# A change to a kernel

A Trainium2 kernel in raw Bass. Each change is traced through the code before it is run; then its result is given, and at the end why.

## The inputs

The reference program's inputs, by name, type and shape:

~~~text
L0_attn_x: float32 [16, 512, 128]
L0_attn_sf_w: float32 [128, 128]
L0_attn_sf_b: float32 [128]
L0_attn_mask: float32 [128, 128]
L0_attn_wq: float32 [128, 128]
L0_attn_bq: float32 [128]
L0_attn_wk: float32 [128, 128]
L0_attn_bk: float32 [128]
L0_attn_wv: float32 [128, 128]
L0_attn_bv: float32 [128]
L0_attn_wo: float32 [128, 128]
L0_attn_bo: float32 [128]
L0_attn_ff1_w: float32 [512, 128]
L0_attn_ff1_b: float32 [512]
L0_attn_ff2_w: float32 [128, 512]
L0_attn_ff2_b: float32 [128]
L0_attn_g1: float32 [128]
L0_attn_b1: float32 [128]
L0_attn_g2: float32 [128]
L0_attn_b2: float32 [128]
L0_attn_g3: float32 [128]
L0_attn_b3: float32 [128]
L0_ffn_wg: float32 [32, 128]
L0_ffn_w1: float32 [32, 128, 128]
L0_ffn_w2: float32 [32, 128, 128]
L0_ffn_w3: float32 [32, 128, 128]
L0_ffn_sw1: float32 [128, 128]
L0_ffn_sw2: float32 [128, 128]
L0_ffn_sw3: float32 [128, 128]
~~~

## The kernel

This version passes the check below. Parts that the changes do not touch are left out, as marked.

~~~python
from contextlib import ExitStack
import concourse.bass as bass
from concourse import mybir
FP32 = mybir.dt.float32
BF16 = mybir.dt.bfloat16
I32 = mybir.dt.int32
U32 = mybir.dt.uint32
ALU = mybir.AluOpType
ACT = mybir.ActivationFunctionType
AX = mybir.AxisListType.X
P = 128
NB, SEQ, D = 16, 512, 128
TILES = SEQ // P
NH, DH = 16, 8
FFC = 4
NE, TOPK, GROUPS, TOPG = 32, 4, 8, 4
GE = NE // GROUPS
NTOK = NB * SEQ
CAP = int(1.25 * NTOK * TOPK / NE)
CT = CAP // P
W_AT, ID_AT = D, D + NE
ROW = D + NE + 1
SLOTS = 20
PARTS_Q = (0, 1, 2, 0, 1, 0)
PARTS_K = (0, 0, 0, 1, 1, 2)
NS = len(PARTS_Q)
LN_EPS, SUM_EPS = 1e-5, 1e-9
PE_AT = {"t1": -18, "sf": -15, "t2": -10, "q": -9, "k": -7, "v": -5, "pv": (3, 5, 6, 5), "by_token": 9, "ct": 27, "wo": 29, "t3": 35, "ff1": (36, 37, 37, 38), "ff2": (41, 41, 42, 42), "t4": 48, "logits": 52, "counts": 67}
ACT_AT = {"n1T": -18, "n2T": -10, "q_out": -9, "k_out": -7, "q_part2": -7, "k_part2": -6, "save": 6, "ctT": 28, "n3T": 35, "h1": (36, 37, 37, 38), "x2T": 48, "exp": 55}
DVE_AT = {"stats0": -23, "aggr0": -22, "norm0": -19, "x1": -15, "stats1": -14, "aggr1": -13, "norm1": -11, "v_out": -3, "den": 9, "rden": 10, "ctx": 11, "xm": 29, "stats2": 31, "aggr2": 32, "norm2": 34, "xf": 42, "stats3": 43, "aggr3": 45, "norm3": 47, "lg": 52, "group_max": 53, "group_top": 54, "group_idx": 55, "ex_sum": 56, "rz": 57, "group_eq": 56, "group_left": 57, "masked": 58, "top": 59, "top_idx": 60, "top_eq": 61, "sel": 64, "pos": 68, "weight_sum": 68, "over": 69, "rws": 70, "chosen": 71, "slots8": 72, "idx": 73}
POOL_AT = {"xsf": -23, "rstd0": -22, "rstd1": -12, "x1b": -8, "xfb": -8, "q_less1": -8, "k_less1": -6, "q_less2": -6, "k_less2": -5, "rstd2": 32, "xs": 31, "rstd3": 46, "exs": 54, "sw": 58, "wm": 67, "row": 71, "scatter": (73, 74, 74, 75, 77, 77, 78, 78, 78, 79, 80, 81, 82, 83, 84, 85)}
FAR = 65536.0
class Batch:
    def __init__(self, r, k, copies=2):
        self.r, self.k, self.copies = r, k, copies
        self.n = copies * r + k
        self.par = k % copies
        self.half = r + k // copies
    def shift(self, by):
        return Batch(self.r, self.k + by, self.copies)
    def live(self):
        return not isinstance(self.n, int) or 0 <= self.n < NB
def after(engine, semaphore, value):
    if isinstance(value, int) and value <= 0:
        return
    engine.wait_ge(semaphore, value)
def due(b, slot, at):
    sequence = b.shift(-(at // SLOTS))
    return sequence if at % SLOTS == slot and sequence.live() else None
def done_before(sequence, at, other):
    count = sequence.n - (other - at) // SLOTS
    return min(count, NB) if isinstance(count, int) else count
def run_sequences(engine, iteration):
    for b in range(-2, 6):
        iteration(Batch(0, b))
    with engine.Fori(3, NB // 2 - 1) as r:
        iteration(Batch(r, 0))
        iteration(Batch(r, 1))
    for b in range(NB - 2, NB + 4):
        iteration(Batch(0, b))
def build(nc, x, sfT, maskT, wqT, wkT, wvT, woT, ff1T, ff2T, sf_b, bq, bk, bv, bo, ff1_b, ff2_b,
# ... lines 62 to 64 left out
    slots = nc.dram_tensor("slots", [NE * CAP, ROW], FP32, kind="Internal").ap()
    slots_v = slots.rearrange("(e c p) r -> e p c r", p=P, c=CT)
    ysum = [nc.dram_tensor(f"ysum{i}", [NTOK + CAP, D], FP32, kind="Internal").ap() for i in range(2)]
    ysum_v = [y[0:NTOK, :].rearrange("(b t p) d -> b p t d", p=P, t=TILES) for y in ysum]
    z = nc.dram_tensor("z", [NTOK, D], FP32, kind="Internal").ap()
    z_v = z.rearrange("(b t p) d -> b p t d", p=P, t=TILES)
    xT = nc.dram_tensor("xT", [NB, D, SEQ], FP32, kind="Internal").ap()
    with ExitStack() as ctx:
        place = ctx
        def sb(name, shape, dt=FP32):
            return place.enter_context(nc.sbuf_tensor(name, shape, dt))
        def pair(name, shape, dt=FP32):
            return [sb(f"{name}_{i}", shape, dt) for i in range(2)]
        def sem(name):
            return ctx.enter_context(nc.semaphore(name))
        SFT, MASKT, SFW = sb("SFT", [P, D]), sb("MASKT", [P, D]), sb("SFW", [P, D])
        WQ, WK, WV, WO = sb("WQ", [P, D]), sb("WK", [P, D]), sb("WV", [P, D]), sb("WO", [P, D])
        FF1, FF2 = sb("FF1", [P, FFC * P]), sb("FF2", [P, FFC, D])
        WG = sb("WG", [P, NE])
        SW1, SW2, SW3 = sb("SW1", [P, D]), sb("SW2", [P, D]), sb("SW3", [P, D])
        SFB, BV, BO, FF2B = sb("SFB", [P, D]), sb("BV", [P, D]), sb("BO", [P, D]), sb("FF2B", [P, D])
        BQ, BK, BQS = sb("BQ", [P, 1]), sb("BK", [P, 1]), sb("BQS", [P, 1])
        G1, B1, G2, B2 = sb("G1", [P, 1]), sb("B1", [P, 1]), sb("G2", [P, 1]), sb("B2", [P, 1])
        G3, B3, FF1B = sb("G3", [P, 1]), sb("B3", [P, 1]), sb("FF1B", [P, FFC])
        IDENT = sb("IDENT", [P, P])
        CAUSAL = sb("CAUSAL", [P, 2 * P])
        EARLIER, ALLONE = sb("EARLIER", [P, P], BF16), sb("ALLONE", [P, P], BF16)
        NEGHALF, EPS, ZERO, STEP = (sb(n, [P, TILES]) for n in ("NEGHALF", "EPS", "ZERO", "STEP"))
        IOTA_I = sb("IOTA_I", [P, NE], I32)
        IOTA_E, SLOT0 = sb("IOTA_E", [P, NE]), sb("SLOT0", [P, NE])
        TOK_I, TOK = sb("TOK_I", [P, CT], I32), sb("TOK", [P, CT])
        FILL = sb("FILL", [P, CT, ROW])
        TICK, HOLD, POOL_HOLD = sb("TICK", [P, 1]), sb("HOLD", [P, 9]), sb("POOL_HOLD", [P, TILES])
        HOLDS = pair("HOLDS", [P, 1])
        seq_scope = ExitStack()
        place = seq_scope
        X, X1B, XFB = pair("X", [P, TILES, D]), pair("X1B", [P, TILES, D]), pair("XFB", [P, TILES, D])
        X1 = sb("X1", [P, TILES, D])
        XM = sb("XM", [P, TILES, D])
        XS = sb("XS", [P, TILES, D])
        NORM_C, NORM_D = sb("NORM_C", [P, TILES, D]), sb("NORM_D", [P, TILES, D])
        NORM = [NORM_C, NORM_C, NORM_D]
        NORMT_C, NORMT_D = sb("NORMT_C", [P, SEQ]), sb("NORMT_D", [P, SEQ])
        NORMT = [NORMT_C, NORMT_C, NORMT_D]
        STATS = [sb(f"STATS{i}", [P, TILES, 6]) for i in range(4)]
        MV = [sb(f"MV{i}", [P, TILES, 2]) for i in range(4)]
        VE = [sb(f"VE{i}", [P, TILES]) for i in range(4)]
        RSTD = [sb(f"RSTD{i}", [P, TILES]) for i in range(4)]
        QF, KF = sb("QF", [P, SEQ]), sb("KF", [P, SEQ])
        QP = [sb(f"QP{i}", [P, SEQ], BF16) for i in range(3)]
        KP = [sb(f"KP{i}", [P, SEQ], BF16) for i in range(3)]
        QS, KS = pair("QS", [P, NH, SEQ], BF16), pair("KS", [P, NH, SEQ], BF16)
        VONE = pair("VONE", [P, TILES, NH, DH + 1])
        ATT = pair("ATT", [P, 5, 2, 512])
        OSB = sb("OSB", [P, SEQ])
        DEN, RDEN = sb("DEN", [P, TILES, 4]), sb("RDEN", [P, TILES, 4])
        CTX, CTXT = sb("CTX", [P, TILES, D]), sb("CTXT", [P, SEQ])
        H1 = sb("H1", [P, FFC, SEQ])
        ROWS = pair("ROWS", [P, TILES, ROW])
        X2T = sb("X2T", [P, SEQ])
        LG, ML = sb("LG", [P, TILES, NE]), sb("ML", [P, TILES, NE])
        GM, GM8 = sb("GM", [P, TILES, GROUPS]), sb("GM8", [P, TILES, 8])
        GI, IX = sb("GI", [P, TILES, 8], U32), sb("IX", [P, TILES, 8], U32)
        RMAX, ZSUM, RZ = sb("RMAX", [P, TILES]), sb("ZSUM", [P, TILES]), sb("RZ", [P, TILES])
        NEG, LEFT = sb("NEG", [P, TILES * GROUPS, TOPG]), sb("LEFT", [P, TILES * GROUPS])
        M8 = sb("M8", [P, TILES, 8])
        EQE = sb("EQE", [P, TILES, NE, TOPK])
        SEL = sb("SEL", [P, TILES + 1, NE], BF16)
        EXS, EX, SW, WM = (sb(n, [P, TILES, NE]) for n in ("EXS", "EX", "SW", "WM"))
        WS, WSE, RWS = sb("WS", [P, TILES]), sb("WSE", [P, TILES]), sb("RWS", [P, TILES])
        POS, PB, OVER, PO, PV = (sb(n, [P, TILES, NE]) for n in ("POS", "PB", "OVER", "PO", "PV"))
        CARRY, TOTAL = sb("CARRY", [P, NE]), sb("TOTAL", [P, NE])
        D8 = sb("D8", [P, TILES, 8])
        IDX = pair("IDX", [P, TILES, TOPK], I32)
        SC = ctx.enter_context(nc.psum_tensor("SC", [P, 4, 512], FP32))
        O = ctx.enter_context(nc.psum_tensor("O", [P, 512], FP32))
        LA = ctx.enter_context(nc.psum_tensor("LA", [P, 512], FP32))
        LB = ctx.enter_context(nc.psum_tensor("LB", [P, 512], FP32))
        LC = ctx.enter_context(nc.psum_tensor("LC", [P, 512], FP32))
        const_in, filled = sem("const_in"), sem("filled")
# ... lines 145 to 149 left out
        tok_next = sem("tok_next")
        setup_pool, setup_dve, setup_act = sem("setup_pool"), sem("setup_dve"), sem("setup_act")
        second_zeroed = sem("second_zeroed")
        dve_slots = sem("dve_slots")
# ... lines 154 to 168 left out
        (x2_ready, t4_done, x2T_ready, logits_done, lg_ready, rmax_ready, exs_ready, ex_ready, rz_ready,
         sw_ready, sel_ready, wm_ready, counts_done, pos_ready, carry_ready, rws_ready, row_ready,
         idx_ready) = (sem(n) for n in (
            "x2_ready", "t4_done", "x2T_ready", "logits_done", "lg_ready", "rmax_ready", "exs_ready", "ex_ready",
            "rz_ready", "sw_ready", "sel_ready", "wm_ready", "counts_done", "pos_ready", "carry_ready",
            "rws_ready", "row_ready", "idx_ready"))
        consts = [(SFT[:, :], sfT), (MASKT[:, :], maskT), (WQ[:, :], wqT), (WK[:, :], wkT), (WV[:, :], wvT),
                  (WO[:, :], woT), (FF1[:, :], ff1T), (FF2[:, :, :], ff2T.rearrange("(c f) d -> f c d", f=P)),
                  (WG[:, :], wgT), (SW1[:, :], sw1), (SW2[:, :], sw2), (SW3[:, :], sw3),
                  (SFB[:, :], sf_b.partition_broadcast(P)), (BV[:, :], bv.partition_broadcast(P)),
                  (BO[:, :], bo.partition_broadcast(P)), (FF2B[:, :], ff2_b.partition_broadcast(P)),
                  (BQ[:, :], bq), (BK[:, :], bk), (G1[:, :], g1), (B1[:, :], b1), (G2[:, :], g2),
                  (B2[:, :], b2), (G3[:, :], g3), (B3[:, :], b3), (FF1B[:, :], ff1_b)]
        CONST_IN = 16 * len(consts)
        SETUP_POOL, SETUP_DVE = 16, 10
        WHOLE = NTOK // CAP
        FILLS = NE + WHOLE + 3
        STACKED = 16 * 2 * NS
        SENT = 16 * TILES * TOPK
        seq_block = seq_scope.enter_context(nc.Block())
        @seq_block.sync
        def _(sp):
            sp.dma_start(X[0][:, :, :], x_v[0]).then_inc(x_in[0], 16)
            for dst, src in consts[0::2]:
                sp.dma_start(dst, src).then_inc(const_in, 16)
            def iteration(b):
                c, e, nxt = b.shift(1), b.shift(-2), b.shift(2)
                if nxt.live() and not (isinstance(nxt.n, int) and nxt.n == 0):
                    after(sp, x_used, nxt.n - 1)
                    sp.dma_start(X[nxt.par][:, :, :], x_v[bass.ds(nxt.n, 1)].rearrange("o p t d -> (o p) t d")
                                 ).then_inc(x_in[nxt.par], 16)
                if e.live():
                    sp.wait_ge(x2_ready, e.n + 1)
                    sp.dma_start(ysum_v[0][bass.ds(e.n, 1)].rearrange("o p t d -> (o p) t d"),
                                 ROWS[e.par][:, :, 0:D]).then_inc(y_stored[e.par], 16)
                    sp.wait_ge(x2T_ready, e.n + 1)
                    sp.dma_start(xT[bass.ds(e.n, 1)].rearrange("o d t -> (o d) t"), X2T[:, :]).then_inc(xT_saved, 16)
                if c.live():
                    after(sp, sc_ready, SLOTS * (c.n - 1))
                    if isinstance(c.n, int) and c.n == 1:
                        sp.wait_ge(second_zeroed, 2)
                    for stack, parts, order, ready in (
                            (QS, QP, PARTS_Q, (q01_ready, q2_ready, q3_ready)),
                            (KS, KP, PARTS_K, (k01_ready, k2_ready, k3_ready))):
                        for part in range(3):
                            sp.wait_ge(ready[part], c.n + 1)
                            for at in range(NS):
                                if order[at] == part:
                                    sp.dma_start(
                                        stack[c.par][DH * at:DH * (at + 1), :, :],
                                        parts[part][:, :].rearrange_multi_partition(
                                            "(d h) t -> d h t", d=DH).to_physical()
                                    ).then_inc(stack_in[c.par], 16)
            run_sequences(sp, iteration)
        @seq_block.gpsimd
        def _(pool):
            nc.gpsimd.memset(IDENT[:, :], 0.0).then_inc(setup_pool, 1)
            nc.gpsimd.memset(CAUSAL[:, :], 1.0).then_inc(setup_pool, 1)
# ... lines 227 to 229 left out
            nc.gpsimd.memset(ZERO[:, :], 0.0).then_inc(setup_pool, 1)
            nc.gpsimd.memset(STEP[:, :], float(SEQ)).then_inc(setup_pool, 1)
            nc.gpsimd.iota(IOTA_I[:, :], pattern=[[1, NE]], base=0, channel_multiplier=0).then_inc(setup_pool, 1)
            nc.gpsimd.iota(TOK_I[:, :], pattern=[[P, CT]], base=0, channel_multiplier=1).then_inc(setup_pool, 1)
# ... lines 234 to 244 left out
            nc.gpsimd.tensor_scalar(SLOT0[:, :], IOTA_E[:, :], float(CAP), 1.0, ALU.mult, ALU.add
                                    ).then_inc(setup_pool, 1)
            nc.gpsimd.memset(KS[0][:, :, :], 0.0).then_inc(setup_pool, 1)
            pool.wait_ge(const_in, CONST_IN)
            last_slot = pool.to_reg(NE * CAP - 1)
            def rstd(i, b):
                pool.wait_ge(aggr_done[i], b.n + 1)
                nc.gpsimd.tensor_tensor(VE[i][:, :], MV[i][:, :, 1], EPS[:, :], ALU.add).then_inc(eps_added[i], 1)
                pool.wait_ge(eps_added[i], b.n + 1)
                nc.gpsimd.tensor_tensor(RSTD[i][:, :], VE[i][:, :], NEGHALF[:, :], ALU.pow
                                        ).then_inc(rstd_ready[i], 1)
            def row_bc(vec):
                return vec[:, :].unsqueeze(1).to_broadcast([P, TILES, D])
            def scatter(f, at):
                tile, k = divmod(at, TOPK)
                if at == 0:
# ... lines 261 to 270 left out
            def iteration(b):
                for s in range(SLOTS):
                    if isinstance(b.n, int) and b.n == -1 and s in (4, 14):
                        nc.gpsimd.memset((QS, KS)[s == 14][1][:, :, :], 0.0).then_inc(second_zeroed, 1)
                    if c := due(b, s, POOL_AT["xsf"]):
                        pool.wait_ge(x_in[c.par], 16 * (c.half + 1))
# ... lines 277 to 331 left out
                    if f := due(b, s, POOL_AT["row"]):
# ... lines 333 to 337 left out
                        nc.gpsimd.tensor_tensor(ROWS[f.par][:, :, ID_AT], TOK[:, 0:TILES], ZERO[:, :], ALU.add
                                                ).then_inc(row_ready, 1)
                    for at in range(TILES * TOPK):
                        if f := due(b, s, POOL_AT["scatter"][at]):
                            scatter(f, at)
            run_sequences(pool, iteration)
        @seq_block.vector
        def _(dve):
            ticks = [0]
            def base(b):
                return (b.n + 2) * SLOTS
            nc.vector.memset(FILL[:, :, :], 0.0).then_inc(setup_dve, 1)
            nc.vector.memset(ALLONE[:, :], 1.0).then_inc(setup_dve, 1)
            nc.vector.memset(SEL[:, :, :], 0.0).then_inc(setup_dve, 1)
            nc.vector.memset(CARRY[:, :], 0.0).then_inc(setup_dve, 1)
            nc.vector.memset(O[:, :], 0.0).then_inc(setup_dve, 1)
            nc.vector.memset(QS[0][:, :, :], 0.0).then_inc(setup_dve, 1)
            dve.wait_ge(setup_pool, SETUP_POOL)
            for i in range(2):
                nc.vector.memset(VONE[i][:, :, :, DH:DH + 1], 1.0).then_inc(setup_dve, 1)
            dve.wait_ge(setup_dve, 1)
            nc.vector.tensor_scalar(FILL[:, :, ID_AT], TOK[:, :], float(NTOK), None, ALU.add).then_inc(setup_dve, 1)
            dve.wait_ge(const_in, CONST_IN)
            nc.vector.tensor_tensor(SFW[:, :], SFT[:, :], MASKT[:, :], ALU.mult).then_inc(setup_dve, 1)
            def hold(place):
                nc.vector.memset(HOLD[:, place:place + 1], 0.0)
            def stats(i, src):
                for t in range(TILES):
                    last = nc.vector.bn_stats(STATS[i][:, t, :], src[:, t, :])
                return last
            def aggregate(i):
                hold(i)
                for t in range(TILES):
                    last = nc.vector.bn_aggr(MV[i][:, t, :], STATS[i][:, t, :])
                last.then_inc(aggr_done[i], 1)
            def normalise(i, dst, src, b):
                dve.wait_ge(rstd_ready[i], b.n + 1)
                for t in range(TILES):
                    last = nc.vector.tensor_scalar(dst[:, t, 0:D], src[:, t, :], MV[i][:, t, 0:1],
                                                   RSTD[i][:, t:t + 1], ALU.subtract, ALU.mult)
                return last
            def tiles(psum):
                return psum[:, :].rearrange("p (t d) -> p t d", t=TILES)
            def mask_group(b, s):
                hg, j = divmod(s, 5)
# ... lines 383 to 398 left out
            def context(b, hg, step):
                lc = LC[:, :].rearrange("p (t h r) -> p t h r", t=TILES, h=4)
                if step == 0:
                    dve.wait_ge(ot_done, 4 * b.n + hg + 1)
                    return nc.vector.tensor_scalar(DEN[:, :, :], lc[:, :, :, DH], SUM_EPS, None, ALU.add)
                if step == 1:
                    return nc.vector.reciprocal(RDEN[:, :, :], DEN[:, :, :])
                dst = CTX[:, :, 4 * DH * hg:4 * DH * (hg + 1)].rearrange("p t (h c) -> p t h c", h=4)
                if hg == 0:
                    after(dve, ct_done, b.n)
                nc.vector.tensor_tensor(dst, lc[:, :, :, 0:DH],
                                        RDEN[:, :, :].unsqueeze(3).to_broadcast([P, TILES, 4, DH]),
                                        ALU.mult).then_inc(ctx_ready, 1)
                return None
            def iteration(b):
                for s in range(SLOTS):
# ... lines 415 to 437 left out
                    if c := due(b, s, DVE_AT["v_out"]):
                        dve.wait_ge(v_done, c.n + 1)
                        after(dve, pv_done, 4 * (c.n - 1))
                        nc.vector.tensor_tensor(
                            VONE[c.par][:, :, :, 0:DH], LA[:, :].rearrange("p (t h c) -> p t h c", t=TILES, h=NH),
                            BV[:, :].rearrange("p (h c) -> p h c", h=NH).unsqueeze(1).to_broadcast(
                                [P, TILES, NH, DH]), ALU.add).then_inc(v_ready, 1)
                        last = None
                    for step, name in enumerate(("den", "rden", "ctx")):
# ... lines 447 to 576 left out
        def _(act):
            def rows_of(y, first, last):
                return y[first:last, :].rearrange("(c p) d -> p c d", p=P)
            fills = [(slots_v[i], FILL[:, :, :]) for i in range(NE)]
            fills += [(rows_of(ysum[1], i * CAP, (i + 1) * CAP), FILL[:, :, 0:D]) for i in range(WHOLE)]
            fills += [(rows_of(ysum[1], WHOLE * CAP, NTOK), FILL[:, 0:(NTOK - WHOLE * CAP) // P, 0:D])]
            fills += [(rows_of(y, NTOK, NTOK + CAP), FILL[:, :, 0:D]) for y in ysum]
            assert len(fills) == FILLS
            for dst, src in consts[1::2]:
                act.dma_start(dst, src).then_inc(const_in, 16)
            act.wait_ge(setup_dve, SETUP_DVE - 1)
            act.wait_ge(const_in, CONST_IN)
            nc.scalar.mul(BQS[:, :], BQ[:, :], DH ** -0.5).then_inc(setup_act, 1)
            def relu_group(b, s):
                hg, j = divmod(s, 5)
                act.wait_ge(relu_dve, SLOTS * b.n + s + 1)
                if j == 0:
                    after(act, pv_done, 4 * b.n + hg - 1)
                src = SC[:, 2 * (s % 2):2 * (s % 2) + 2, :]
                dst = ATT[hg % 2][:, j, :, :]
                if j < 4:
                    lo = P if j < 2 else 2 * P
                    src, dst = src[:, :, lo:512], dst[:, :, lo:512]
                else:
                    src = src.rearrange("p a (h q) -> p (a h) q", h=2)[:, :, P:2 * P]
                    dst = dst.rearrange("p a (h q) -> p (a h) q", h=2)[:, :, P:2 * P]
                nc.scalar.activation(dst, src, ACT.Relu).then_inc(relu_act, 1)
            def save_context(b, hg):
                act.wait_ge(pv_done, 4 * b.n + hg + 1)
                after(act, ot_done, 4 * b.n + hg)
                nc.scalar.copy(OSB[:, :], O[:, :]).then_inc(o_saved, 1)
            def iteration(b):
                for s in range(SLOTS):
                    if isinstance(b.n, int) and 2 <= s < 13 and 0 <= 11 * b.n + s - 2 < FILLS:
                        dst, src = fills[11 * b.n + s - 2]
                        act.dma_start(dst, src).then_inc(filled, 16)
                    if b.live():
                        relu_group(b, s)
# ... lines 615 to 617 left out
                    if c := due(b, s, ACT_AT["n1T"]):
                        act.wait_ge(t1_done, c.n + 1)
                        after(act, v_done, c.n)
                        nc.scalar.activation(NORMT[0][:, :], LA[:, :], ACT.Identity, bias=B1[:, :],
                                             scale=G1[:, :]).then_inc(n1T_ready, 1)
                    if c := due(b, s, ACT_AT["n2T"]):
                        act.wait_ge(t2_done, c.n + 1)
                        act.wait_ge(sf_done, c.n + 1)
                        nc.scalar.activation(NORMT[1][:, :], LA[:, :], ACT.Identity, bias=B2[:, :],
                                             scale=G2[:, :]).then_inc(n2T_ready, 1)
                    if c := due(b, s, ACT_AT["q_out"]):
                        act.wait_ge(q_done, c.n + 1)
# ... lines 630 to 635 left out
                        nc.scalar.activation(QP[0][:, :], LA[:, :], ACT.Identity, bias=BQS[:, :],
                                             scale=DH ** -0.5).then_inc(q01_ready, 1)
                    if c := due(b, s, ACT_AT["k_out"]):
                        act.wait_ge(k_done, c.n + 1)
# ... lines 640 to 676 left out
        def _(pe):
            pe.wait_ge(setup_dve, SETUP_DVE)
            pe.wait_ge(setup_pool, SETUP_POOL)
            pe.wait_ge(const_in, CONST_IN)
            LA_USERS = {"t1": (n1T_ready, 1, 1), "logits": (lg_ready, 1, 1), "sf": (x1_ready, 1, 1),
                        "t2": (n2T_ready, 1, 1), "q": (q01_ready, 1, 1), "k": (k01_ready, 1, 1),
                        "v": (v_ready, 1, 1), "counts": (pos_ready, 1, 1)}
            LB_USERS = {"ct": (ctT_ready, 1, 1), "wo": (xm_ready, 1, 1),
                        "t3": (n3T_ready, 1, 1), "ff2": (xf_ready, 1, 1)}
            LC_USERS = {"t4": (x2T_ready, 1, 1)}
# ... lines 687 to 689 left out
            def start_of(user):
                if user.startswith("by_token"):
                    return PE_AT["by_token"] + 5 * int(user[-1])
                at = PE_AT[user.split("_")[0]]
                return at[int(user[-1]) if user.startswith("ff1") else 0] if isinstance(at, tuple) else at
            def bank_read(users, user, sequence):
                start = start_of(user)
                others = sorted((name for name in users if name != user),
                                key=lambda name: (start - start_of(name)) % SLOTS)
                for name in others[:1] if not isinstance(sequence.n, int) else others:
                    semaphore, counts, which = users[name]
                    count = done_before(sequence, start, start_of(name))
                    if not isinstance(count, int) or count > 0:
                        pe.wait_ge(semaphore, counts * (count - 1) + which)
            def transposes(psum, src):
                for t in range(TILES):
                    last = nc.tensor.transpose(psum[:, t * P:(t + 1) * P], src(t), IDENT[:, :])
                return last
            def by_token(psum, srcT, weight, width):
                for t in range(TILES):
                    last = nc.tensor.matmul(psum[:, t * width:(t + 1) * width], srcT[:, t * P:(t + 1) * P],
                                            weight, start=True, stop=True)
                return last
            def scores(b, s):
                hg, j = divmod(s, 5)
                if s == 0:
                    pe.wait_ge(stack_in[b.par], STACKED * (b.half + 1))
                after(pe, relu_act, SLOTS * b.n + s - 1)
                q, k = QS[b.par], KS[b.par]
                bank = 2 * (s % 2)
                def block(head, at, col, key):
                    return nc.tensor.matmul(SC[:, at, col:col + SEQ - key * P], k[:, head, key * P:(key + 1) * P],
                                            q[:, head, key * P:SEQ], start=True, stop=True)
                for i in range(2):
                    head = 4 * hg + 2 * (j % 2) + i
                    if j < 2:
                        last = block(head, bank + i, 0, 0)
                    elif j < 4:
                        block(head, bank + i, 0, 3)
                        last = block(head, bank + i, P, 1)
                    else:
                        block(4 * hg + 2 * i, bank + i, 0, 2)
                        last = block(4 * hg + 2 * i + 1, bank + i, 2 * P, 2)
                last.then_inc(sc_ready, 1)
            def context(b, hg, key):
                pe.wait_ge(relu_act, SLOTS * b.n + 5 * hg + (2, 4, 5, 4)[key])
                if key == 0:
                    pe.wait_ge(v_ready, b.n + 1)
                    after(pe, o_saved, 4 * b.n + hg)
                a = ATT[hg % 2]
                for i in range(4):
                    if key == 0:
                        att = a[:, i // 2, i % 2, :]
                    elif key == 1:
                        att = a[:, 2 + i // 2, i % 2, P:512]
                    elif key == 2:
                        att = a[:, 4, i // 2, 2 * P * (i % 2):2 * P * (i % 2 + 1)]
                    else:
                        att = a[:, 2 + i // 2, i % 2, 0:P]
                    last = nc.tensor.matmul(O[32 * i:32 * i + DH + 1, key * P:SEQ], VONE[b.par][:, key, 4 * hg + i, :],
                                            att, start=key == 0, stop=key == 2)
                if key == 2:
                    last.then_inc(pv_done, 1)
            def context_by_token(b, hg):
                pe.wait_ge(o_saved, 4 * b.n + hg + 1)
                bank_read(LC_USERS, f"by_token_{hg}", b)
                transposes(LC, lambda t: OSB[:, t * P:(t + 1) * P]).then_inc(ot_done, 1)
            def iteration(b):
                for s in range(SLOTS):
                    if b.live():
                        scores(b, s)
                    for key in (0, 1, 3, 2):
                        for hg in range(4):
                            if q := due(b, s, PE_AT["pv"][key] + 5 * hg):
                                context(q, hg, key)
                    for hg in range(4):
                        if q := due(b, s, PE_AT["by_token"] + 5 * hg):
# ... lines 767 to 788 left out
                    if c := due(b, s, PE_AT["v"]):
                        bank_read(LA_USERS, "v", c)
                        by_token(LA, NORMT[1], WV[:, :], D).then_inc(v_done, 1)
                    if d := due(b, s, PE_AT["ct"]):
                        pe.wait_ge(ctx_ready, 4 * (d.n + 1))
# ... lines 794 to 803 left out
                    for i in range(FFC):
                        if d := due(b, s, PE_AT["ff1"][i]):
# ... lines 806 to 808 left out
                            nc.tensor.matmul((LB, LC)[i % 2][:, :], FF1[:, i * P:(i + 1) * P], NORMT[2][:, :],
                                             start=True, stop=True).then_inc(ff1_done, 1)
                    for t in range(TILES):
                        if d := due(b, s, PE_AT["ff2"][t]):
# ... lines 813 to 844 left out
        LIST = pair("LIST", [P, CT, ROW])
        WCOL = pair("WCOL", [P, CT])
        IDS = pair("IDS", [P, CT], I32)
        XE, SH, HT = pair("XE", [P, SEQ]), pair("SH", [P, SEQ]), pair("HT", [P, SEQ])
        XSH = sb("XSH", [P, SEQ])
        OUTB, ZB = pair("OUTB", [P, CT, D]), sb("ZB", [P, TILES, D])
# ... lines 851 to 856 left out
        PAIRS = NE // 2
        SHARED = 2
        CHUNKS = [(0, 0, 4), (0, 4, 4), (0, 8, 2), (SHARED, 0, 2), (1, 0, 4), (1, 4, 4), (1, 8, 2), (SHARED, 2, 2)]
        NCH = len(CHUNKS)
        OWN = [k for k, ch in enumerate(CHUNKS) if ch[0] != SHARED]
        LISTED, ADDED = 16 * 5, 16 * CT
        T_BANK, H1_BANK = [SC[:, 0, :], SC[:, 1, :]], [SC[:, 2, :], SC[:, 3, :]]
        H3_BANK, OUT_BANK = [LA[:, :], LB[:, :]], [LC[:, :], O[:, :]]
        block = experts_scope.enter_context(nc.Block())
        def run_pairs(engine, pair_of):
            pair_of(0, True, False)
            with engine.Fori(1, PAIRS - 1) as p:
                pair_of(p, False, False)
            pair_of(PAIRS - 1, False, True)
        @block.sync
        def _(sp):
            for i in range(2):
                sp.wait_ge(rows_sent[i], SENT * NB // 2)
                sp.wait_ge(y_stored[i], 16 * NB // 2)
            sp.wait_ge(xT_saved, 16 * NB)
            def store_z(p):
                sp.wait_ge(out_saved, (p + 1) * NCH)
                sp.dma_start(z_v[bass.ds(p, 1)].rearrange("o p t d -> (o p) t d"), ZB[:, :, :]).then_inc(z_stored, 16)
            def pair_of(p, first, last):
                for q in range(2):
                    e = p * 2 + q
                    after(sp, out_saved, (p - 1) * NCH + 4 * q + 3)
                    sp.dma_start(LIST[q][:, :, :], slots_v[bass.ds(e, 1)].rearrange("o p c r -> (o p) c r")
                                 ).then_inc(list_in[q], 16)
                    sp.dma_start(WCOL[q][:, :].unsqueeze(2),
                                 slots_v[bass.ds(e, 1), :, :, bass.ds(e + W_AT, 1)].rearrange(
                                     "o p c r -> (o p) c r"), allow_slow_non_contiguous=True).then_inc(list_in[q], 16)
                    for dst, src in ((W1, w1), (W3, w3), (W2, w2)):
                        sp.dma_start(dst[q][:, :], src[bass.ds(e, 1)].rearrange("o i j -> (o i) j")
                                     ).then_inc(list_in[q], 16)
                if not first:
                    store_z(p - 1)
                sp.dma_start(XSH[:, :], xT[bass.ds(p, 1)].rearrange("o d t -> (o d) t")).then_inc(xsh_in, 16)
                if last:
                    store_z(p)
            run_pairs(sp, pair_of)
        @block.gpsimd
        def _(pool):
            def pair_of(p, first, last):
                for q in range(2):
                    pool.wait_ge(ids_ready, p * 2 + q + 1)
                    if not first:
                        pool.wait_ge(added[q], p * ADDED)
                    for k, (who, tile0, n) in enumerate(CHUNKS):
                        if who != q:
                            continue
                        if k % 4 < 2:
                            pool.wait_ge(out_saved, p * NCH + k + 1 + k % 4)
                            after(pool, held, p * 4 + q * 2 + k % 4)
                            nc.gpsimd.tensor_tensor(POOL_HOLD[:, :], ZERO[:, :], ZERO[:, :], ALU.add).then_inc(held, 1)
                        for tile in range(tile0, tile0 + n):
                            pool.indirect_dma_start(
                                out=ysum[q][:, :],
                                out_offset=bass.IndirectOffsetOnAxis(ap=IDS[q][:, tile:tile + 1], axis=0),
                                in_=OUTB[q][:, tile, :], in_offset=None, compute_op=ALU.add,
                            ).then_inc(added[q], 16)
            run_pairs(pool, pair_of)
        @block.scalar
        def _(act):
            def evacuate(p, j):
                act.wait_ge(tr_done, p * len(OWN) + j + 1)
                n = CHUNKS[OWN[j]][2] * P
                back = (p * NCH + OWN[j - 2] + 1) if j >= 2 else (p - 1) * NCH + OWN[j - 2] + 1
                after(act, h_done, back)
                nc.scalar.copy(XE[j % 2][:, 0:n], T_BANK[j % 2][:, 0:n]).then_inc(xe_ready, 1)
            def pair_of(p, first, last):
                if first:
                    evacuate(p, 0)
                for k, (who, tile0, n) in enumerate(CHUNKS):
                    nxt = (k + 1) % NCH
                    if nxt in OWN and not (last and nxt == 0):
                        evacuate(p + (nxt == 0), OWN.index(nxt))
                    act.wait_ge(h_done, p * NCH + k + 1)
                    after(act, ht_ready, p * NCH + k - 1)
                    nc.scalar.activation(SH[k % 2][:, 0:n * P], H1_BANK[k % 2][:, 0:n * P], ACT.Silu
                                         ).then_inc(silu_done, 1)
            run_pairs(act, pair_of)
        @block.vector
        def _(dve):
            def save(p, k):
                who, tile0, n = CHUNKS[k]
                dve.wait_ge(ffn_done, p * NCH + k + 1)
                src = OUT_BANK[k % 2][:, 0:n * P].rearrange("p (t d) -> p t d", d=D)
                if who == SHARED:
                    if tile0 == 0:
                        after(dve, z_stored, p * 16)
                    nc.vector.tensor_copy(ZB[:, tile0:tile0 + n, :], src).then_inc(out_saved, 1)
                else:
                    if tile0 == 0:
                        after(dve, added[who], p * ADDED)
                    nc.vector.tensor_tensor(
                        OUTB[who][:, tile0:tile0 + n, :], src,
                        WCOL[who][:, tile0:tile0 + n].unsqueeze(2).to_broadcast([P, n, D]), ALU.mult
                    ).then_inc(out_saved, 1)
            def pair_of(p, first, last):
                for k, (who, tile0, n) in enumerate(CHUNKS):
                    if who != SHARED and tile0 == 0:
                        dve.wait_ge(list_in[who], (p + 1) * LISTED)
                        after(dve, added[who], p * ADDED)
                        nc.vector.tensor_copy(IDS[who][:, :], LIST[who][:, :, ID_AT]).then_inc(ids_ready, 1)
                    dve.wait_ge(silu_done, p * NCH + k + 1)
                    after(dve, ffn_done, p * NCH + k - 1)
                    nc.vector.tensor_tensor(HT[k % 2][:, 0:n * P], SH[k % 2][:, 0:n * P],
                                            H3_BANK[k % 2][:, 0:n * P], ALU.mult).then_inc(ht_ready, 1)
                    if k > 0:
                        save(p, k - 1)
                    elif not first:
                        save(p - 1, NCH - 1)
                if last:
                    save(p, NCH - 1)
            run_pairs(dve, pair_of)
        @block.tensor
        def _(pe):
            def transpose(p, j):
                who, tile0, n = CHUNKS[OWN[j]]
                if tile0 == 0:
                    pe.wait_ge(list_in[who], (p + 1) * LISTED)
                after(pe, xe_ready, p * len(OWN) + j - 1)
                for t in range(n):
                    last = nc.tensor.transpose(T_BANK[j % 2][:, t * P:(t + 1) * P], LIST[who][:, tile0 + t, 0:D],
                                               IDENT[:, :])
                last.then_inc(tr_done, 1)
            def up(p, k):
                who, tile0, n = CHUNKS[k]
                if who == SHARED:
                    pe.wait_ge(xsh_in, (p + 1) * 16)
                    moving, first_w, third_w = XSH[:, tile0 * P:(tile0 + n) * P], SW1, SW3
                else:
                    j = OWN.index(k)
                    pe.wait_ge(xe_ready, p * len(OWN) + j + 1)
                    moving, first_w, third_w = XE[j % 2][:, 0:n * P], W1[who], W3[who]
                after(pe, ht_ready, p * NCH + k - 1)
                nc.tensor.matmul(H1_BANK[k % 2][:, 0:n * P], first_w[:, :], moving, start=True, stop=True)
                nc.tensor.matmul(H3_BANK[k % 2][:, 0:n * P], third_w[:, :], moving, start=True, stop=True
                                 ).then_inc(h_done, 1)
            def down(p, k):
                who, tile0, n = CHUNKS[k]
                pe.wait_ge(ht_ready, p * NCH + k + 1)
                after(pe, out_saved, p * NCH + k - 1)
                for t in range(n):
                    last = nc.tensor.matmul(OUT_BANK[k % 2][:, t * P:(t + 1) * P], HT[k % 2][:, t * P:(t + 1) * P],
                                            (SW2 if who == SHARED else W2[who])[:, :], start=True, stop=True)
                last.then_inc(ffn_done, 1)
            def pair_of(p, first, last):
                if first:
                    transpose(p, 0)
                for k in range(NCH):
                    nxt = (k + 1) % NCH
                    if nxt in OWN and not (last and nxt == 0):
                        transpose(p + (nxt == 0), OWN.index(nxt))
                    up(p, k)
                    if k > 0:
                        down(p, k - 1)
                    elif not first:
                        down(p - 1, NCH - 1)
                if last:
                    down(p, NCH - 1)
            run_pairs(pe, pair_of)
# ... lines 1020 to 1022 left out
        DEPTH = 8
        Y0, Y1, Z, RES = ([sb(f"{name}_{i}", [P, TILES, D]) for i in range(DEPTH)] for name in ("Y0", "Y1", "Z", "RES"))
        FSTATS, FMV = ([sb(f"{name}_{i}", [P, TILES, width]) for i in range(DEPTH)]
                       for name, width in (("FSTATS", 6), ("FMV", 2)))
        FVE, FRSTD = ([sb(f"{name}_{i}", [P, TILES]) for i in range(DEPTH)] for name in ("FVE", "FRSTD"))
# ... lines 1028 to 1031 left out
        block = final_scope.enter_context(nc.Block())
        def run_last(engine, step, lag):
            for b in range(DEPTH):
                step(Batch(0, b, DEPTH))
            with engine.Fori(1, NB // DEPTH) as r:
                for k in range(DEPTH):
                    step(Batch(r, k, DEPTH))
            for b in range(NB, NB + lag):
                step(Batch(0, b, DEPTH))
        @block.sync
        def _(sp):
            for q in range(2):
                sp.wait_ge(added[q], ADDED * PAIRS)
            sp.wait_ge(z_stored, 16 * PAIRS)
            def load(b):
                after(sp, res_ready, b.n - DEPTH + 1)
                for dst, src in ((Y0, ysum_v[0]), (Y1, ysum_v[1]), (Z, z_v)):
                    sp.dma_start(dst[b.par][:, :, :], src[bass.ds(b.n, 1)].rearrange("o p t d -> (o p) t d")
                                 ).then_inc(y_in[b.par], 16)
            run_last(sp, load, 0)
        @block.gpsimd
        def _(pool):
            def step(b):
                if b.live():
                    pool.wait_ge(part_ready, b.n + 1)
                    nc.gpsimd.tensor_tensor(Y0[b.par][:, :, :], Y0[b.par][:, :, :], Z[b.par][:, :, :], ALU.add
                                            ).then_inc(sum_ready, 1)
                a = b.shift(-2)
                if a.live():
                    pool.wait_ge(faggr_done, a.n + 1)
                    nc.gpsimd.tensor_tensor(FVE[a.par][:, :], FMV[a.par][:, :, 1], EPS[:, :], ALU.add
                                            ).then_inc(feps_added, 1)
                    pool.wait_ge(feps_added, a.n + 1)
                    nc.gpsimd.tensor_tensor(FRSTD[a.par][:, :], FVE[a.par][:, :], NEGHALF[:, :], ALU.pow
                                            ).then_inc(frstd_ready, 1)
            run_last(pool, step, 2)
        @block.vector
        def _(dve):
            def step(b):
                if b.live():
                    dve.wait_ge(y_in[b.par], 48 * (b.half + 1))
                    nc.vector.tensor_tensor(Y0[b.par][:, :, :], Y0[b.par][:, :, :], Y1[b.par][:, :, :], ALU.add
                                            ).then_inc(part_ready, 1)
                a = b.shift(-1)
                if a.live():
                    dve.wait_ge(sum_ready, a.n + 1)
                    for t in range(TILES):
                        last = nc.vector.bn_stats(FSTATS[a.par][:, t, :], Y0[a.par][:, t, :])
                    last.then_inc(fstats_done, 1)
                a = b.shift(-3)
                if a.live():
                    dve.wait_ge(frstd_ready, a.n + 1)
                    after(dve, out_stored[a.par], 16 * a.half)
                    for t in range(TILES):
                        last = nc.vector.tensor_scalar(RES[a.par][:, t, :], Y0[a.par][:, t, :], FMV[a.par][:, t, 0:1],
                                                       FRSTD[a.par][:, t:t + 1], ALU.subtract, ALU.mult)
                    last.then_inc(res_ready, 1)
                a = b.shift(-1)
                if a.live():
                    dve.wait_ge(fstats_done, a.n + 1)
                    after(dve, res_ready, a.n - DEPTH + 1)
                    nc.vector.memset(HOLDS[a.k % 2][:, :], 0.0)
                    for t in range(TILES):
                        last = nc.vector.bn_aggr(FMV[a.par][:, t, :], FSTATS[a.par][:, t, :])
                    last.then_inc(faggr_done, 1)
            run_last(dve, step, 3)
        @block.scalar
        def _(act):
            def store(b):
                act.wait_ge(res_ready, b.n + 1)
                act.dma_start(out_v[bass.ds(b.n, 1)].rearrange("o p t d -> (o p) t d"), RES[b.par][:, :, :]
                              ).then_inc(out_stored[b.par], 16)
            run_last(act, store, 0)
            for stored in out_stored:
                act.wait_ge(stored, 16 * NB // DEPTH)
        final_scope.close()
_INS = ["x", "sfT", "maskT", "wqT", "wkT", "wvT", "woT", "ff1T", "ff2T", "sf_b", "bq", "bk", "bv", "bo", "ff1_b",
        "ff2_b", "g1", "b1", "g2", "b2", "g3", "b3", "wgT", "w1", "w2", "w3", "sw1", "sw2", "sw3"]
def kernel(**inputs):
# ... lines 1111 to 1116 left out
    def by_width(w):
        w = _np.asarray(w)
        return w.reshape(NH, DH, -1).transpose(1, 0, 2).reshape(w.shape[0], -1)
    def col(v):
        return _np.asarray(v).reshape(-1, 1)
    laid = {"x": a["x"], "sfT": a["sf_w"].T, "maskT": a["mask"].T, "wqT": by_width(a["wq"]).T,
# ... lines 1123 to 1130 left out
    for name in _INS:
        v = _np.ascontiguousarray(laid[name])
        arrays[f"in_{name}_dram"] = v
        args.append(nc.dram_tensor(f"in_{name}_dram", v.shape, _mybir.dt.from_np(v.dtype), kind="ExternalInput").ap())
    args.append(nc.dram_tensor("out_0_dram", (NB, SEQ, D), _mybir.dt.float32, kind="ExternalOutput").ap())
# ... lines 1136 to 1139 left out
~~~

## The check

Each version is built for the chip and then run in the instruction-level simulator with its race detector on. The run must end, and the outputs must be finite and agree with the reference within bounds. A version can fail by a data race, a semaphore race, a deadlock, NaN or inf, wrong values, a read of memory that it has not written, or a refusal by the build. The simulator fills memory that was never written with NaN and refuses most reads of bytes that still belong to an earlier tile.

## Change 1, to the kernel above

~~~diff
--- before.py
+++ after.py
@@ -24,6 +24,7 @@
 PARTS_Q = (0, 1, 2, 0, 1, 0)
 PARTS_K = (0, 0, 0, 1, 1, 2)
 NS = len(PARTS_Q)
+SIDES, NH2, DEPTH_S = 2, NH // 2, 8
 LN_EPS, SUM_EPS = 1e-5, 1e-9
 PE_AT = {"t1": -18, "sf": -15, "t2": -10, "q": -9, "k": -7, "v": -5, "pv": (3, 5, 6, 5), "by_token": 9, "ct": 27, "wo": 29, "t3": 35, "ff1": (36, 37, 37, 38), "ff2": (41, 41, 42, 42), "t4": 48, "logits": 52, "counts": 67}
 ACT_AT = {"n1T": -18, "n2T": -10, "q_out": -9, "k_out": -7, "q_part2": -7, "k_part2": -6, "save": 6, "ctT": 28, "n3T": 35, "h1": (36, 37, 37, 38), "x2T": 48, "exp": 55}
@@ -113,7 +114,7 @@
         QF, KF = sb("QF", [P, SEQ]), sb("KF", [P, SEQ])
         QP = [sb(f"QP{i}", [P, SEQ], BF16) for i in range(3)]
         KP = [sb(f"KP{i}", [P, SEQ], BF16) for i in range(3)]
-        QS, KS = pair("QS", [P, NH, SEQ], BF16), pair("KS", [P, NH, SEQ], BF16)
+        QS, KS = pair("QS", [P, NH2, SEQ], BF16), pair("KS", [P, NH2, SEQ], BF16)
         VONE = pair("VONE", [P, TILES, NH, DH + 1])
         ATT = pair("ATT", [P, 5, 2, 512])
         OSB = sb("OSB", [P, SEQ])
@@ -172,15 +173,17 @@
             "x2_ready", "t4_done", "x2T_ready", "logits_done", "lg_ready", "rmax_ready", "exs_ready", "ex_ready",
             "rz_ready", "sw_ready", "sel_ready", "wm_ready", "counts_done", "pos_ready", "carry_ready",
             "rws_ready", "row_ready", "idx_ready"))
-        consts = [(SFT[:, :], sfT), (MASKT[:, :], maskT), (WQ[:, :], wqT), (WK[:, :], wkT), (WV[:, :], wvT),
+        consts = [(SFT[:, :], sfT), (MASKT[:, :], maskT), (H1[:, 0, 0:D], wqT), (H1[:, 1, 0:D], wkT), (WV[:, :], wvT),
                   (WO[:, :], woT), (FF1[:, :], ff1T), (FF2[:, :, :], ff2T.rearrange("(c f) d -> f c d", f=P)),
                   (WG[:, :], wgT), (SW1[:, :], sw1), (SW2[:, :], sw2), (SW3[:, :], sw3),
                   (SFB[:, :], sf_b.partition_broadcast(P)), (BV[:, :], bv.partition_broadcast(P)),
                   (BO[:, :], bo.partition_broadcast(P)), (FF2B[:, :], ff2_b.partition_broadcast(P)),
-                  (BQ[:, :], bq), (BK[:, :], bk), (G1[:, :], g1), (B1[:, :], b1), (G2[:, :], g2),
+                  *[(bias[SIDES * 32 * i:SIDES * 32 * (i + 1), :], col.rearrange(
+                      "(d h i) o -> i d h o", d=DH, i=SIDES)[i]) for bias, col in ((BQ, bq), (BK, bk))
+                    for i in range(SIDES)], (G1[:, :], g1), (B1[:, :], b1), (G2[:, :], g2),
                   (B2[:, :], b2), (G3[:, :], g3), (B3[:, :], b3), (FF1B[:, :], ff1_b)]
         CONST_IN = 16 * len(consts)
-        SETUP_POOL, SETUP_DVE = 16, 10
+        SETUP_POOL, SETUP_DVE = 16, 12
         WHOLE = NTOK // CAP
         FILLS = NE + WHOLE + 3
         STACKED = 16 * 2 * NS
@@ -190,7 +193,7 @@
         def _(sp):
             sp.dma_start(X[0][:, :, :], x_v[0]).then_inc(x_in[0], 16)
             for dst, src in consts[0::2]:
-                sp.dma_start(dst, src).then_inc(const_in, 16)
+                sp.dma_start(dst, src, allow_slow_non_contiguous=True).then_inc(const_in, 16)
             def iteration(b):
                 c, e, nxt = b.shift(1), b.shift(-2), b.shift(2)
                 if nxt.live() and not (isinstance(nxt.n, int) and nxt.n == 0):
@@ -215,9 +218,9 @@
                             for at in range(NS):
                                 if order[at] == part:
                                     sp.dma_start(
-                                        stack[c.par][DH * at:DH * (at + 1), :, :],
+                                        stack[c.par][at:P:DEPTH_S, :, :],
                                         parts[part][:, :].rearrange_multi_partition(
-                                            "(d h) t -> d h t", d=DH).to_physical()
+                                            "(g h) t -> g h t", g=SIDES * DH).to_physical()
                                     ).then_inc(stack_in[c.par], 16)
             run_sequences(sp, iteration)
         @seq_block.gpsimd
@@ -359,6 +362,10 @@
             nc.vector.tensor_scalar(FILL[:, :, ID_AT], TOK[:, :], float(NTOK), None, ALU.add).then_inc(setup_dve, 1)
             dve.wait_ge(const_in, CONST_IN)
             nc.vector.tensor_tensor(SFW[:, :], SFT[:, :], MASKT[:, :], ALU.mult).then_inc(setup_dve, 1)
+            for i, weight in enumerate((WQ, WK)):
+                nc.vector.tensor_copy(weight[:, :].rearrange("p (i d h) -> p i d h", i=SIDES, d=DH),
+                                      H1[:, i, 0:D].rearrange("p (d h i) -> p i d h", d=DH, i=SIDES)
+                                      ).then_inc(setup_dve, 1)
             def hold(place):
                 nc.vector.memset(HOLD[:, place:place + 1], 0.0)
             def stats(i, src):
@@ -583,8 +590,8 @@
             fills += [(rows_of(y, NTOK, NTOK + CAP), FILL[:, :, 0:D]) for y in ysum]
             assert len(fills) == FILLS
             for dst, src in consts[1::2]:
-                act.dma_start(dst, src).then_inc(const_in, 16)
-            act.wait_ge(setup_dve, SETUP_DVE - 1)
+                act.dma_start(dst, src, allow_slow_non_contiguous=True).then_inc(const_in, 16)
+            act.wait_ge(setup_dve, SETUP_DVE - 3)
             act.wait_ge(const_in, CONST_IN)
             nc.scalar.mul(BQS[:, :], BQ[:, :], DH ** -0.5).then_inc(setup_act, 1)
             def relu_group(b, s):
@@ -718,18 +725,25 @@
                 q, k = QS[b.par], KS[b.par]
                 bank = 2 * (s % 2)
                 def block(head, at, col, key):
-                    return nc.tensor.matmul(SC[:, at, col:col + SEQ - key * P], k[:, head, key * P:(key + 1) * P],
-                                            q[:, head, key * P:SEQ], start=True, stop=True)
-                for i in range(2):
-                    head = 4 * hg + 2 * (j % 2) + i
-                    if j < 2:
-                        last = block(head, bank + i, 0, 0)
-                    elif j < 4:
-                        block(head, bank + i, 0, 3)
-                        last = block(head, bank + i, P, 1)
-                    else:
-                        block(4 * hg + 2 * i, bank + i, 0, 2)
-                        last = block(4 * hg + 2 * i + 1, bank + i, 2 * P, 2)
+                    side = P // SIDES * (head % SIDES)
+                    rows = slice(side, side + P // SIDES)
+                    return nc.tensor.matmul(SC[:, at, col:col + SEQ - key * P],
+                                            k[rows, head // SIDES, key * P:(key + 1) * P],
+                                            q[rows, head // SIDES, key * P:SEQ], start=True, stop=True)
+                head = 4 * hg + 2 * (j % 2)
+                if j < 2:
+                    block(head, bank, 0, 0)
+                    last = block(head + 1, bank + 1, 0, 0)
+                elif j < 4:
+                    block(head, bank, 0, 3)
+                    block(head + 1, bank + 1, 0, 3)
+                    block(head, bank, P, 1)
+                    last = block(head + 1, bank + 1, P, 1)
+                else:
+                    block(4 * hg, bank, 0, 2)
+                    block(4 * hg + 3, bank + 1, 2 * P, 2)
+                    block(4 * hg + 2, bank + 1, 0, 2)
+                    last = block(4 * hg + 1, bank, 2 * P, 2)
                 last.then_inc(sc_ready, 1)
             def context(b, hg, key):
                 pe.wait_ge(relu_act, SLOTS * b.n + 5 * hg + (2, 4, 5, 4)[key])
~~~

### Trace

1. The hunks, in order.
 - Constants: SIDES=2, NH2=8, DEPTH_S=8.
 - QS, KS: [P,16,512] becomes [P,8,512], bf16.
 - `consts`: wqT and wkT land in `H1[:, 0, 0:D]` and `H1[:, 1, 0:D]`; BQ and BK are loaded in two halves. SETUP_DVE goes from 10 to 12.
 - SP: `allow_slow_non_contiguous` on the const loads; stack DMAs write `stack[c.par][at:P:DEPTH_S, :, :]` from a "(g h) t" view.
 - DVE: two copies from H1 into WQ and WK, each incrementing setup_dve.
 - ACT: the same flag, and a wait of SETUP_DVE - 3.
 - PE: `scores` contracts over 64 rows per head, with a new order over the SC banks.

2. Does the weight permutation give the layout that the stacks expect? Host columns are d*16+h. The copy reads "(d h i)" with h of size 8, so old column d*16+2h'+i goes to i*64+8d+h'. Head 2h'+i therefore has its width d at row 64i+8d+h' of QP and KP. Example: head 5, d=3 was column 53; i=1, h'=2, so new column 64+24+2=90, and source offset 48+4+1=53. They agree. Both views are [128,2,8,8] fp32 in SBUF, a legal copy with unit partition step.

3. Do the biases follow? `bias[SIDES * 32 * i:SIDES * 32 * (i + 1), :]` is rows 64i to 64i+63, and source element (i,d,h') is 16d+2h'+i. Row 90 takes element 53, matching step 2. The destination is [64,1] and the source [8,8,1]: 64 elements each, in the same order, and no printed line compares the shapes. The source steps by 2 elements, so short descriptors; the flag is passed on both issuing queues. Legal as printed, though the builder's shape check is unseen.

4. Counts. `consts` had 25 entries and BQ, BK each gain one: 27, so CONST_IN = 432. SP issues 14 and ACT 13, total 27*16=432. For setup_dve: six memsets, two VONE memsets, FILL makes 9, SFW 10, two copies 12. ACT formerly waited 10-1=9 and now waits 12-3=9, the same point. PE waits for 12. All increments come from DVE in program order. Closed.

5. Who writes WQ, WK and H1 before the first use? The copies follow `dve.wait_ge(const_in, CONST_IN)`, so H1[:, 0:2, 0:128] has landed. PE, the matmul reader, does `pe.wait_ge(setup_dve, SETUP_DVE)` with 12, after both copies. H1's next writer is ACT's "h1" stage at offset 36; its lines are left out, but its input comes from a PE matmul incrementing `ff1_done`, and PE starts only after count 12. The staging read is thus ordered before that overwrite.

6. The stack DMA. For at=0 the slice names partitions 0,8,...,120: 16. For at=5: 5,13,...,125: 16. Source is 128 rows split as g=16, h=8, times 512, so [16,8,512] on both sides. With g=8i+d, destination partition is at+8g = 64i+8d+at. Six values of at fill residues 0 to 5. Does stepping 8 partitions break the one-row rule? The Trainium skill's SBUF page puts that rule on compute-engine operands; for DMAs the DMA page warns about non-leading dims that step partitions. Here the SBUF destination steps partitions only in dim 0. The source again goes through `rearrange_multi_partition(...).to_physical()`, now at 16 by 8, again covering 128 rows. STACKED stays 16*2*6=192, and twelve DMAs per sequence still add 16 each.

7. Are residues 6 and 7 written? `memset` covers QS[0] on DVE, KS[0] on Pool, and QS[1], KS[1] through `(QS, KS)[s == 14][1][:, :, :]`, all with full new shapes. Sequence 0's DMAs wait for q01_ready and k01_ready, which follow PE work gated on SETUP_DVE and SETUP_POOL. Sequence 1 waits `second_zeroed` at 2. Each side's 64 rows are 48 data and 16 zeros. The q and k parts line up by at, as before.

8. Reuse. SP waits `sc_ready` at 20*(c.n-1): c=2 needs 20, all of sequence 0's score groups. Only the last matmul of a group increments. Row tiles may overlap in time, but the Trainium skill's TensorE page says matmuls start and end in program order even across tiles, so the last covers the rest.

9. Matmul operands. head%2 picks rows 0:64 or 64:128, head//2 at most 7 in a dimension of 8. Both operands start at the same partition, 0 or 64, an allowed tile position. Output is 128 partitions, at most 512 fp32, one bank. Key 0: 512 columns; key 3 at column 0: 128; key 1 at 128: 384; key 2 at 0 or 256: 256. All end at or before 512.

10. Do the readers find the heads where they did? For j=4, heads 4hg and 4hg+1 are in `bank` at columns 0 and 256, 4hg+2 and 4hg+3 in bank+1 at 0 and 256. `context` key 2 uses `a[:, 4, i // 2, 2 * P * (i % 2)...]`: identical. For j<4, head lies in bank and head+1 in bank+1, as before. Every matmul is start/stop, so no partial sum is lost when bits of a bank are cleared.

11. Row tiles sharing a bank. For j<2 and j<4, each bank is written by one side only: even heads in bank, odd in bank+1. For j=4 the order is side 0 bank, side 1 bank+1, side 0 bank+1, side 1 bank. The second and third are adjacent, on different row tiles and in the same bank, with no semaphore. The PSUM page says different row tiles must not access one bank at once. The third must follow the first on row tile 0; the second starts about 4 ns after the first, so a small overlap at its tail is conceivable on the chip. Column ranges are disjoint (256:512 against 0:256), and issue and completion are in program order. This stays an open risk: it would be a bank conflict only if the detector models concurrent row tiles within one engine's queue.

12. SC reuse across slots: `after(pe, relu_act, SLOTS * b.n + s - 1)` still frees the pair `2 * (s % 2)` used two slots earlier. For s=2 it waits 1, ACT's first group. Consecutive slots use different pairs, j=4 to the next j=0 included. DVE's masking lines are left out.

13. Weighing. Layout, counts, staging, zero rows and bank contents all agree. The riskiest new access is the third j=4 matmul into bank+1, kept after the second only by the PE queue's program order, with disjoint columns. Second is the [64,1] against [8,8,1] bias load, equal in count and order. Neither is a certain fault, so the forecast is a pass, with a PSUM bank conflict as the leading alternative.

Verdict before the run: it passes the check (chance of passing: 64 in 100).

### Result

The version failed with a data race.

~~~text
PsumBankConflict: PSUM bank conflict (core 0): PE WRITE(SC) and the earlier PE WRITE(SC) both use PSUM bank 1, partitions 0-31, and nothing orders them: the earlier instruction is PE instruction #40 and engine PE is only synchronized with PE instructions through #26. PSUM collision: two Tensor Engine matmuls from different row tiles (stationary operands at SBUF partitions 64 and 0, tiling mode 64x128) write the same PSUM bank quadrant (partitions 0-127 and 0-127) without ordering. The PE array runs different row tiles of one tiling mode concurrently; on trn2 this is NRT error 1004 (PSUM_COLLISION) at 4 or more fp32 columns per matmul and silently wrong sums at 1-2 columns.
Prior Instruction I-4947 :  PE Matmult out=[dt.float32@SC_set+768:[[2048, 128], [1, 256]]] in=[dt.bfloat16@QS_0_set+262912:[[4096, 64], [1, 256]], dt.bfloat16@KS_0_set+262912:[[4096, 64], [1, 128]]] start_tensor_calc=True stop_tensor_calc=True tile_size=(64, 128) tile_position=(64, 0) 
Current Instruction I-4948 :  PE Matmult out=[dt.float32@SC_set+512:[[2048, 128], [1, 256]]] in=[dt.bfloat16@QS_0_set+768:[[4096, 64], [1, 256]], dt.bfloat16@KS_0_set+768:[[4096, 64], [1, 128]]] start_tensor_calc=True stop_tensor_calc=True tile_size=(64, 128) tile_position=(0, 0) 
~~~

## Trying a fix

Step 11 found it. I-4947, `block(4 * hg + 3, bank + 1, 2 * P, 2)`, reads row tile 64 and writes SC+768; I-4948, `block(4 * hg + 2, bank + 1, 0, 2)`, reads row tile 0 and writes SC+512. Both are bank 1. Each bank needs one side, with `context` key 2 following.

~~~diff
--- before.py
+++ after.py
@@ -742,7 +742,7 @@
                 else:
                     block(4 * hg, bank, 0, 2)
-                    block(4 * hg + 3, bank + 1, 2 * P, 2)
-                    block(4 * hg + 2, bank + 1, 0, 2)
-                    last = block(4 * hg + 1, bank, 2 * P, 2)
+                    block(4 * hg + 1, bank + 1, 0, 2)
+                    block(4 * hg + 2, bank, 2 * P, 2)
+                    last = block(4 * hg + 3, bank + 1, 2 * P, 2)
                 last.then_inc(sc_ready, 1)
             def context(b, hg, key):
@@ -758,5 +758,5 @@
                         att = a[:, 2 + i // 2, i % 2, P:512]
                     elif key == 2:
-                        att = a[:, 4, i // 2, 2 * P * (i % 2):2 * P * (i % 2 + 1)]
+                        att = a[:, 4, i % 2, 2 * P * (i // 2):2 * P * (i // 2 + 1)]
                     else:
                         att = a[:, 2 + i // 2, i % 2, 0:P]
~~~

Even heads now write only `bank` and odd heads only `bank + 1`, in every group, so no SC bank sees two row tiles. Heads 4hg+1 and 4hg+2 trade places, and the key 2 slice follows them. `relu_group` treats the four blocks alike; the left-out DVE mask likely does too. Counts and space are unchanged. What remains is that mask, or a wrong value or later race that the stopped run had not reached. Chance of passing: 87 in 100.

The patched version passed the check.

The run confirms the patch under this check; it was not run on a chip. It cures the fault: each SC bank's score matmuls come from one row tile, with no added wait, and the 64-row split stays whole. It gives up only the old placement of heads 4hg+1 and 4hg+2. "Each bank needs one side" is this repair's choice: a semaphore would also order the pair. The forecast's word on the mask was a guess at left-out lines. The run does not test the two hunks apart.

## Why change 1 failed

The deciding rule stands in the Trainium skill's PSUM page and in the message: two row tiles of one tiling mode may not write one bank × quadrant without ordering, disjoint columns included. Before the change each head contracted over all 128 rows, so the scores had one row tile and queue order was enough. By the PSUM page 256 columns per matmul can raise error 1004, so a chip is exposed too; overlap of this particular pair is not run.

The trace in hindsight. Step 11 picked out the exact pair and cited the rule, then downgraded it to "an open risk" because the "column ranges are disjoint" and issue and completion are in program order.

Neither point closes it. The guard is by bank × quadrant, not by address. Step 11's "only if the detector models concurrent row tiles" is false too: the rule is the chip's, and the detector only reports a breach of it. The in-order start and end, used in step 8 for the last increment, goes together with row tiles running concurrently, so it excludes no overlap.

Step 11 also passed over the first and fourth matmuls, heads 0 and 1 when `hg` is 0, which share `bank` from opposite sides with no semaphore between them. Step 13's "Neither is a certain fault" falls with it.

Step 10 was right that the reader matched the old placement; keeping that placement is what mixed the sides in a bank. The patched version moves the heads and the reader together.

To carry over. When a change splits a matmul's contraction rows into row tiles, list for each PSUM bank × quadrant which row tiles of one tiling mode write it: two different ones need a wait or an explicit drain between them or must be moved apart, as into separate banks, and neither disjoint columns nor TensorE program order replaces that.
